# A change to a kernel

A Trainium2 kernel in Tile for eight cores. Each change is traced through the code before it is run; then its result is given, and at the end why.

## The reference

~~~python
import numpy as np
import jax
import jax.numpy as jnp
def _softmax(x, axis=-1):
    return jax.nn.softmax(x, axis=axis)
def _gelu(x):
    return jax.nn.gelu(x, approximate=True)
def _silu(x):
    return jax.nn.silu(x)
def _sigmoid(x):
    return jax.nn.sigmoid(x)
def _layernorm(x, axis=-1, eps=1e-05):
    m = jnp.mean(x, axis=axis, keepdims=True)
    v = jnp.var(x, axis=axis, keepdims=True)
    return (x - m) / jnp.sqrt(v + eps)
def _scatter_add(tgt, idx, src, axis=0):
    return tgt.at[idx].add(src)
def _segment_sum(src, seg, n):
    return jax.ops.segment_sum(src, seg, n)
kernel_name = 'mk_prb_d1_jaxref_r4_09bffb'
def setup_float32(seed: int=0):
    np.random.seed(seed)
    _w = jnp.asarray
    def _L0_attn_setup():
        import jax, jax.numpy as jnp
        import numpy as np
        import math
        N_EMBD = 512
        N_HEADS = 16
        HEAD_DIM = N_EMBD // N_HEADS
        CTX = 512
        def alibi_bias(seq_len: int, n_heads: int) -> jnp.ndarray:
            i = jnp.arange(seq_len)[:, None]
            j = jnp.arange(seq_len)[None, :]
            pos = jnp.where(j <= i, (j - i).astype(jnp.float32), 0.0)
            slopes = 2.0 ** (-8.0 / jnp.arange(1, n_heads + 1, dtype=jnp.float32))
            return slopes[:, None, None] * pos[None, :, :]
        def causal_mask(seq_len: int) -> jnp.ndarray:
            i = jnp.arange(seq_len)[:, None]
            j = jnp.arange(seq_len)[None, :]
            return jnp.where(j > i, -jnp.inf, 0.0).astype(jnp.float32)
        key = jax.random.key(0)
        k_x, k_qkv, k_o = jax.random.split(key, 3)
        scale = 1.0 / math.sqrt(N_EMBD)
        x = jax.random.normal(k_x, (2, CTX, N_EMBD), dtype=jnp.float32)
        W_qkv = jax.random.normal(k_qkv, (N_EMBD, 3 * N_EMBD), dtype=jnp.float32) * scale
        W_o = jax.random.normal(k_o, (N_EMBD, N_EMBD), dtype=jnp.float32) * scale
        return {'x': x, 'W_qkv': W_qkv, 'W_o': W_o}
    _L0_attn_in = _L0_attn_setup()
    def _L0_ffn_setup():
        import jax, jax.numpy as jnp
        import numpy as np
        B, S, H, E = (4, 512, 512, 8)
        key = jax.random.key(0)
        k_x, k_wg, k_w, k_b = jax.random.split(key, 4)
        x = jax.random.normal(k_x, (B, S, H), dtype=jnp.float32)
        wg = jax.random.normal(k_wg, (H, E), dtype=jnp.float32) * (1.0 / np.sqrt(H))
        W = jax.random.normal(k_w, (E, H, H), dtype=jnp.float32) * (1.0 / np.sqrt(H))
        b = jax.random.normal(k_b, (E, H), dtype=jnp.float32) * 0.01
        return {'x': x, 'wg': wg, 'W': W, 'b': b}
    _L0_ffn_in = _L0_ffn_setup()
    _d = {'L0_attn_x': _L0_attn_in['x'], 'L0_attn_W_qkv': _L0_attn_in['W_qkv'], 'L0_attn_W_o': _L0_attn_in['W_o'], 'L0_ffn_wg': _L0_ffn_in['wg'], 'L0_ffn_W': _L0_ffn_in['W'], 'L0_ffn_b': _L0_ffn_in['b']}
    _x0 = _d['L0_attn_x']
    _d['L0_attn_x'] = jax.random.normal(jax.random.fold_in(jax.random.key(0), 1), (2, 2048, 512), dtype=_x0.dtype)
    del _x0
    return _d
def reference_float32(L0_attn_x, L0_attn_W_qkv, L0_attn_W_o, L0_ffn_wg, L0_ffn_W, L0_ffn_b):
    def _L0_attn_ref(x, W_qkv, W_o):
        import jax, jax.numpy as jnp
        import numpy as np
        import math
        N_EMBD = 512
        N_HEADS = 16
        HEAD_DIM = N_EMBD // N_HEADS
        CTX = 512
        def alibi_bias(seq_len: int, n_heads: int) -> jnp.ndarray:
            i = jnp.arange(seq_len)[:, None]
            j = jnp.arange(seq_len)[None, :]
            pos = jnp.where(j <= i, (j - i).astype(jnp.float32), 0.0)
            slopes = 2.0 ** (-8.0 / jnp.arange(1, n_heads + 1, dtype=jnp.float32))
            return slopes[:, None, None] * pos[None, :, :]
        def causal_mask(seq_len: int) -> jnp.ndarray:
            i = jnp.arange(seq_len)[:, None]
            j = jnp.arange(seq_len)[None, :]
            return jnp.where(j > i, -jnp.inf, 0.0).astype(jnp.float32)
        bsz, seq_len, n_embd = x.shape
        qkv = jnp.einsum('bsd,de->bse', x, W_qkv)
        q, k, v = jnp.split(qkv, 3, axis=-1)
        def to_heads(t):
            return t.reshape(bsz, seq_len, N_HEADS, HEAD_DIM).transpose(0, 2, 1, 3)
        q, k, v = (to_heads(q), to_heads(k), to_heads(v))
        attn = jnp.einsum('bhqd,bhkd->bhqk', q, k) / math.sqrt(HEAD_DIM)
        attn = attn + alibi_bias(seq_len, N_HEADS)[None] + causal_mask(seq_len)[None, None]
        attn = jax.nn.softmax(attn, axis=-1)
        y = jnp.einsum('bhqk,bhkd->bhqd', attn, v)
        y = y.transpose(0, 2, 1, 3).reshape(bsz, seq_len, n_embd)
        return jnp.einsum('bsd,de->bse', y, W_o)
    def _L0_ffn_ref(x, wg, W, b):
        import jax, jax.numpy as jnp
        import numpy as np
        B, S, H, E = (4, 512, 512, 8)
        Bv, Sv, Hv = x.shape
        Ev = W.shape[0]
        xt = x.reshape(-1, Hv)
        logits = xt @ wg
        probs = jax.nn.softmax(logits, axis=-1)
        idx = jnp.argmax(probs, axis=-1)
        gate = jnp.take_along_axis(probs, idx[:, None], axis=1)
        onehot = jax.nn.one_hot(idx, Ev, dtype=x.dtype)
        expert_out = jnp.einsum('nh,eoh->neo', xt, W) + b[None, :, :]
        combine = onehot * gate
        out = jnp.einsum('ne,neo->no', combine, expert_out)
        return out.reshape(Bv, Sv, Hv)
    x = L0_attn_x
    xn = _layernorm(x, axis=-1)
    x = x + _L0_attn_ref(xn, L0_attn_W_qkv, L0_attn_W_o) + _L0_ffn_ref(xn, L0_ffn_wg, L0_ffn_W, L0_ffn_b)
    return x
_drawn_inputs = setup_float32
def setup_float32(seed=0):
    import zlib
    import numpy as np
    out = dict(_drawn_inputs(seed))
    spreads = {}
    factors = {'L0_ffn_b': 8.0}
    for name, (base, spread) in spreads.items():
        noise = np.random.default_rng([zlib.crc32(name.encode()), seed]).standard_normal(out[name].shape)
        drawn = base * np.exp(spread * noise) if base else spread * noise
        out[name] = jnp.asarray(drawn.astype(out[name].dtype))
    for name, factor in factors.items():
        out[name] = (out[name] * factor).astype(out[name].dtype)
    return out
def setup_inputs():
    return {k: jnp.asarray(v).astype(jnp.bfloat16) for k, v in setup_float32(0).items()}
def reference(**inputs):
    out = reference_float32(**{k: v.astype(jnp.float32) for k, v in inputs.items()})
    return jax.tree.map(lambda v: v.astype(jnp.bfloat16), out)
~~~

## The kernel

This version passes the check below.

~~~python
import math
import ml_dtypes
import numpy as np
import concourse.bass as bass
import concourse.tile as tile
from concourse import mybir
dt = mybir.dt
BF, F32 = dt.bfloat16, dt.float32
AF = mybir.ActivationFunctionType
ALU = mybir.AluOpType
AX = mybir.AxisListType
G8 = [list(range(8))]
NR = 12
def input_shard_spec():
    return {"L0_ffn_W": (("core_a", "core_b", "hbm"), None, None)}
def _bf(a):
    return np.asarray(a, np.float32).astype(ml_dtypes.bfloat16)
def _pieces(v):
    out, r = [], np.float64(np.float32(v))
    for _ in range(3):
        p = np.float64(_bf(r).astype(np.float32))
        out.append(p)
        r = r - p
    return out
def _alibi_tables():
    t = np.zeros((4, 4, 2, NR, 2048), np.float32)
    pos = np.arange(2048)
    blk, loc = (pos // 128) * 128, pos % 128
    for hc in range(4):
        for half in range(2):
            for z in range(2):
                h = 4 * hc + half + 2 * z
                slope = np.float32(2.0) ** np.float32(-8.0 / (h + 1))
                s = _pieces(slope)
                q, k = t[hc, half, z], t[hc, 2 + half, z]
                for r in range(3):
                    k[r], q[r] = blk, s[r]
                    k[3 + r], q[3 + r] = loc, s[r]
                    k[6 + r], q[6 + r] = s[r], -blk
                    k[9 + r], q[9 + r] = s[r], -loc
    return _bf(t)
def kernel(tc: tile.TileContext, ins: dict, outs: list) -> None:
    nc = tc.nc
    x, wqkv, wo = ins["L0_attn_x"], ins["L0_attn_W_qkv"], ins["L0_attn_W_o"]
    wg, we, eb = ins["L0_ffn_wg"], ins["L0_ffn_W"], ins["L0_ffn_b"]
    out = outs[0]
    P = 128
    tabs = nc.inline_tensor(_alibi_tables(), name="alibi_tabs")
    mk = np.zeros((P, 4), np.float32)
    r = np.arange(P) // 32
    sc = 1.0 / math.sqrt(32.0)
    mk[:, 0] = (r % 2 == 0) * sc
    mk[:, 1] = (r % 2 == 1) * sc
    mk[:, 2] = r % 2 == 0
    mk[:, 3] = r % 2 == 1
    mkd = nc.inline_tensor(mk, name="rowmask")
    cz = np.zeros((P, 448), np.float32)
    rr = np.arange(64)
    for z in (0, 64):
        cz[z + rr, rr] = 1.0
        cz[z + rr, 128 + 64 + rr] = 1.0
        cz[z : z + 64, 256:320] = np.where(rr[None, :] < rr[:, None], -1e30, 0.0)
        cz[z : z + 64, 320:448] = np.where(np.arange(128)[None, :] < 64 + rr[:, None], -1e30, 0.0)
    czd = nc.inline_tensor(_bf(cz), name="causal")
    from contextlib import ExitStack
    with ExitStack() as st:
        cst = st.enter_context(tc.sbuf_pool(name="cst", bufs=1))
        xin = st.enter_context(tc.sbuf_pool(name="xin", bufs=2))
        wk = st.enter_context(tc.sbuf_pool(name="wk", bufs=4))
        sm = st.enter_context(tc.sbuf_pool(name="sm", bufs=4))
        pp = st.enter_context(tc.sbuf_pool(name="pp", bufs=6))
        ps_s = st.enter_context(tc.psum_pool(name="ps_s", bufs=2))
        ps_a = st.enter_context(tc.psum_pool(name="ps_a", bufs=1))
        ps_o = st.enter_context(tc.psum_pool(name="ps_o", bufs=2))
        pid = nc.sync.partition_id()
        pida = nc.scalar.partition_id()
        pidt = nc.tensor.partition_id()
        b4 = (pidt // 4) * 4
        xo = cst.tile([P, 4, 512], BF, name="xo")
        xv = x[bass.ds(pid // 4, 1), :, :].rearrange("b (g j p) d -> j p (b g) d", j=4, p=P)
        for g in range(4):
            nc.sync.dma_start(
                out=xo[:, g : g + 1, :], in_=xv[bass.ds(pid % 4, 1), :, g : g + 1, :].rearrange("a p g d -> (a p) g d")
            )
        ident = cst.tile([P, P], BF, name="ident")
        nc.gpsimd.memset(ident[:], 0.0)
        nc.gpsimd.affine_select(
            out=ident[:], in_=ident[:], compare_op=ALU.not_equal, fill=1.0,
            base=0, pattern=[[-1, P]], channel_multiplier=1,
        )
        wq = cst.tile([P, 4, 3, P], BF, name="wq")
        wv = wqkv[:, :].rearrange("(k p) (s c) -> p k s c", p=P, s=3)
        for s in range(3):
            nc.scalar.dma_start(out=wq[:, :, s, :], in_=wv[:, :, s, bass.ds((pida % 4) * P, P)])
        msk = cst.tile([P, 4], F32, name="msk")
        nc.scalar.dma_start(out=msk[:], in_=mkd[:, :])
        cau = cst.tile([P, 448], BF, name="cau")
        nc.scalar.dma_start(out=cau[:], in_=czd[:, :])
        tab = [cst.tile([P, 2048], BF, name=f"tab{i}") for i in range(4)]
        for i in range(4):
            (nc.vector if i % 2 else nc.gpsimd).memset(tab[i][:].bitcast(dt.uint32), 0)
            for z in range(2):
                base = 64 * z + (32 if i % 2 == 0 else 0)
                nc.scalar.dma_start(
                    out=tab[i][base : base + NR, :],
                    in_=tabs[bass.ds(pida % 4, 1), i, z, :, :].rearrange("a r n -> (a r) n"),
                )
        wet = cst.tile([P, 4, 512], BF, name="wet")
        nc.sync.dma_start(out=wet[:], in_=we[0, :, :].rearrange("(t p) h -> p t h", p=P))
        wgt = cst.tile([P, 4, 8], BF, name="wgt")
        nc.sync.dma_start(out=wgt[:], in_=wg[:, :].rearrange("(k p) e -> p k e", p=P))
        ebt = cst.tile([8, 512], BF, name="ebt")
        nc.sync.dma_start(out=ebt[:], in_=eb[:, :])
        wot = cst.tile([P, 4, 512], BF, name="wot")
        nc.sync.dma_start(out=wot[:], in_=wo[:, :].rearrange("(k p) o -> p k o", p=P))
        nhalf = cst.tile([P, 4], F32, name="nhalf")
        nc.gpsimd.memset(nhalf[:], -0.5)
        def transpose4(src, dst, cp):
            pt = ps_o.tile([P, 4, P], BF, name="pt", tag="o")
            for k in range(4):
                nc.tensor.transpose(out=pt[:, k, :], in_=src[:, k * P : (k + 1) * P], identity=ident[:])
            cp(dst, pt[:])
        vcopy = lambda o, i: nc.vector.tensor_copy(o, i)
        scopy = lambda o, i: nc.scalar.copy(o, i)
        QT = [[cst.tile([P, 512], BF, name=f"q{g}{h}") for h in range(2)] for g in range(4)]
        KT = [[cst.tile([P, 512], BF, name=f"k{g}{h}") for h in range(2)] for g in range(4)]
        VT = [cst.tile([P, 4, 4, 33], BF, name=f"v{g}") for g in range(4)]
        for g in range(4):
            nc.gpsimd.memset(VT[g][:, :, :, 32:33], 1.0)
        xno = cst.tile([P, 4, 512], BF, name="xno")
        xoT = [cst.tile([P, 4, P], BF, name=f"xoT{g}") for g in range(4)]
        XA = [cst.tile([P, 4, 8, P], BF, name=f"XA{g}") for g in range(4)]
        mv = cst.tile([P, 4, 2], F32, name="mv")
        rs = cst.tile([P, 4], F32, name="rs")
        def norm(i):
            bs = sm.tile([P, 6], F32, name="bs")
            nc.vector.bn_stats(out=bs[:], in_=xo[:, i, :])
            nc.vector.bn_aggr(out=mv[:, i, :], in_=bs[:])
            ve = sm.tile([P, 1], F32, name="ve")
            nc.vector.tensor_scalar_add(ve[:], mv[:, i, 1:2], 1e-5)
            nc.gpsimd.tensor_tensor(out=rs[:, i : i + 1], in0=ve[:], in1=nhalf[:, 0:1], op=ALU.pow)
            nm = sm.tile([P, 1], F32, name="nm")
            nc.vector.scalar_tensor_tensor(
                out=nm[:], in0=mv[:, i, 0:1], scalar=-1.0, in1=rs[:, i : i + 1], op0=ALU.mult, op1=ALU.mult
            )
            nc.vector.tensor_scalar(
                out=xno[:, i, :], in0=xo[:, i, :], scalar1=rs[:, i : i + 1], scalar2=nm[:], op0=ALU.mult, op1=ALU.add
            )
            transpose4(xno[:, i, :], xoT[i][:], scopy)
            with tc.collective(replica_groups=G8, shared_outs=[XA[i][:]], sems=1) as cc:
                (recv,) = cc.sems
                inc = cc.remote_dma_broadcast_einops(
                    XA[i][:], xoT[i][:], remote_sem=recv, repeat="R p k c -> S p k R c"
                )
                cc.wait_inc(recv, inc, acquire=[XA[i][:]])
        def prep(g):
            for s, dst in ((0, QT[g]), (1, KT[g])):
                ps = ps_o.tile([P, 512], F32, name="pqk", tag="o")
                for k in range(4):
                    nc.tensor.matmul(
                        ps[:], wq[:, k, s, :], XA[g][:, k, bass.ds(b4, 4), :], start=(k == 0), stop=(k == 3)
                    )
                    yield 512
                for h in range(2):
                    nc.vector.scalar_tensor_tensor(
                        out=dst[h][:], in0=ps[:], scalar=msk[:, 2 * s + h : 2 * s + h + 1],
                        in1=tab[2 * s + h][:, g * 512 : (g + 1) * 512], op0=ALU.mult, op1=ALU.add,
                    )
            ps = ps_o.tile([P, 4, 4, 32], F32, name="pv", tag="o")
            for i in range(4):
                for k in range(4):
                    nc.tensor.matmul(
                        ps[:, i, :, :], XA[g][:, k, bass.ds(b4 + i, 1), :].rearrange("p a c -> p (a c)"), wq[:, k, 2, :],
                        start=(k == 0), stop=(k == 3),
                    )
                yield 512
            (scopy if g == 0 else vcopy)(VT[g][:, :, :, 0:32], ps[:])
        zer = cst.tile([P, 264], BF, name="zer")
        nc.gpsimd.memset(zer[:], 0.0)
        yT = [cst.tile([P, 2, 512], BF, name=f"yT{g}") for g in range(4)]
        class Attn:
            def __init__(self, t):
                self.t, self.g, self.c0 = t, t // 2, (t % 2) * 256
                self.units = [(t, 0), (t, 1)] + [(m, h) for m in range(t) for h in range(2)]
                self.P = {}
                self.acc = None
            def qk(self, n):
                m, half = self.units[n]
                diag = m == self.t
                g, c0 = self.g, self.c0
                S = ps_s.tile([P, 2, 512], F32, name="S")
                for j in range(2):
                    kb = 2 * m + j
                    q0 = 128 if diag and j else 0
                    for hh in range(2):
                        z = slice(64 * hh, 64 * hh + 64)
                        nc.tensor.matmul(
                            S[:, hh, j * 256 : j * 256 + 256 - q0],
                            KT[kb // 4][half][z, (kb % 4) * P : (kb % 4 + 1) * P],
                            QT[g][half][z, c0 + q0 : c0 + 256],
                            start=True, stop=not diag, skip_group_check=diag,
                        )
                    if diag:
                        for lo, n_, c in ((0, 64, 256), (128, 128, 320)):
                            for hh in range(2):
                                z = slice(64 * hh, 64 * hh + 64)
                                nc.tensor.matmul(
                                    S[:, hh, j * 256 : j * 256 + n_], cau[z, lo : lo + 128], cau[z, c : c + n_],
                                    start=False, stop=(lo > 0), skip_group_check=True,
                                )
                w = 384 if diag else 512
                Pt = pp.tile([P, 2, 512], BF, name="Pt")
                nc.scalar.activation(Pt[:, :, 0:w], S[:, :, 0:w], AF.Exp)
                self.P[n] = Pt
            def pv(self, n):
                m, half = self.units[n]
                diag = m == self.t
                if self.acc is None:
                    self.acc = [ps_a.tile([P, 2, 4, 33], F32, name=f"acc{z}") for z in range(2)]
                    for z in range(2):
                        zs = slice(64 * z, 64 * z + 64)
                        nc.tensor.matmul(
                            self.acc[z][:], zer[zs, 0:P], zer[zs, :], start=True, stop=False, skip_group_check=True
                        )
                Pt = self.P.pop(n)
                for j in range(2):
                    kb = 2 * m + j
                    for hh in range(2):
                        head = half + 2 * hh
                        for qb in range(1 if diag and j else 0, 2):
                            c = 256 + (qb - 1) * P if diag and j else j * 256 + qb * P
                            for z in range(2):
                                zs = slice(64 * z, 64 * z + 64)
                                nc.tensor.matmul(
                                    self.acc[z][:, qb, head, :], Pt[zs, hh, c : c + P], VT[kb // 4][zs, kb % 4, head, :],
                                    start=False, stop=(n == len(self.units) - 1), skip_group_check=True,
                                )
            def norm(self):
                acc = self.acc
                o1 = wk.tile([P, 2, 4, 33], F32, name="o1", bufs=2)
                nc.vector.tensor_copy(o1[:], acc[1][:])
                o0 = wk.tile([P, 2, 4, 33], F32, name="o0", bufs=2)
                nc.vector.tensor_tensor(out=o0[:], in0=acc[0][:], in1=o1[:], op=ALU.add)
                rec = sm.tile([P, 2, 4, 1], F32, name="rec")
                nc.vector.reciprocal(rec[:], o0[:, :, :, 32:33])
                self.y = wk.tile([P, 2, 4, 32], BF, name="y")
                nc.vector.tensor_tensor(
                    out=self.y[:], in0=o0[:, :, :, 0:32], in1=rec[:].to_broadcast([P, 2, 4, 32]), op=ALU.mult
                )
            def trans(self):
                pt = ps_o.tile([P, 2, P], BF, name="pty", tag="o")
                for qb in range(2):
                    nc.tensor.transpose(
                        out=pt[:, qb, :], in_=self.y[:, qb, :, :].rearrange("p h d -> p (h d)"), identity=ident[:]
                    )
                for d in range(2):
                    nc.vector.tensor_copy(
                        yT[self.g][:, d, self.c0 : self.c0 + 256], pt[:].rearrange("p a b -> p (a b)")
                    )
        Wall = cst.tile([P, 8, 2048], BF, name="Wall")
        wT = cst.tile([P, 4, 512], BF, name="wT")
        acc_m = cst.tile([P, 4, 512], F32, name="acc_m")
        comb = cst.tile([P, 4, 8], F32, name="comb")
        combT = cst.tile([8, 512], BF, name="combT")
        def share_w():
            for tt in range(4):
                transpose4(wet[:, tt, :], wT[:, :, tt * P : (tt + 1) * P], vcopy)
                yield 512
            with tc.collective(replica_groups=G8, shared_outs=[Wall[:]], sems=1) as cc:
                (recv,) = cc.sems
                inc = cc.remote_dma_broadcast_einops(
                    Wall[:], wT[:].rearrange("p k o -> p (k o)"), remote_sem=recv, repeat="R p f -> S p R f"
                )
                cc.wait_inc(recv, inc, acquire=[Wall[:]])
        iota8 = cst.tile([P, 8], F32, name="iota8")
        nc.gpsimd.iota(iota8[:], pattern=[[1, 8]], base=0, channel_multiplier=0, allow_small_or_imprecise_dtypes=True)
        ones = cst.tile([P, P], BF, name="ones")
        nc.gpsimd.memset(ones[:], 1.0)
        def route():
            sg = ps_o.tile([P, 8], F32, name="sg", tag="o")
            for k in range(4):
                nc.tensor.matmul(sg[:], ones[:], wgt[:, k, :], start=(k == 0), stop=(k == 3))
            sgs = sm.tile([P, 8], F32, name="sgs", bufs=1)
            nc.vector.tensor_copy(sgs[:], sg[:])
            nmean = sm.tile([P, 4], F32, name="nmean", bufs=1)
            nc.vector.tensor_scalar_mul(nmean[:], mv[:, :, 0], -1.0)
            lg = sm.tile([P, 4, 8], F32, name="lg", bufs=1)
            mx = sm.tile([P, 4, 8], F32, name="mx", bufs=1)
            ix = sm.tile([P, 4, 8], dt.uint32, name="ix", bufs=1)
            ixf = sm.tile([P, 4], F32, name="ixf", bufs=1)
            ssum = sm.tile([P, 4], F32, name="ssum", bufs=1)
            for i in range(4):
                xr = wk.tile([P, 4, P], BF, name="xr")
                transpose4(xo[:, i, :], xr[:], vcopy)
                yield 512
                pl = ps_o.tile([P, 8], F32, name="pl", tag="o")
                for k in range(4):
                    nc.tensor.matmul(pl[:], xr[:, k, :], wgt[:, k, :], start=(k == 0), stop=(k == 3))
                nc.vector.scalar_tensor_tensor(
                    out=lg[:, i, :], in0=sgs[:], scalar=nmean[:, i : i + 1], in1=pl[:], op0=ALU.mult, op1=ALU.add
                )
                nc.vector.tensor_scalar_mul(lg[:, i, :], lg[:, i, :], rs[:, i : i + 1])
                nc.vector.max(out=mx[:, i, :], in_=lg[:, i, :])
                nc.vector.max_index(out=ix[:, i, :], in_max=mx[:, i, :], in_values=lg[:, i, :])
            nmx = sm.tile([P, 4, 1], F32, name="nmx", bufs=1)
            nc.vector.tensor_copy(ixf[:], ix[:, :, 0])
            nc.vector.tensor_copy(nmx[:], mx[:, :, 0:1])
            nc.vector.tensor_tensor(out=lg[:], in0=lg[:], in1=nmx[:].to_broadcast([P, 4, 8]), op=ALU.subtract)
            el = sm.tile([P, 4, 8], F32, name="el", bufs=1)
            nc.scalar.activation(el[:], lg[:], AF.Exp)
            nc.vector.reduce_sum(out=ssum[:], in_=el[:], axis=AX.X)
            gate = sm.tile([P, 4], F32, name="gate", bufs=1)
            nc.vector.reciprocal(gate[:], ssum[:])
            cb = sm.tile([P, 8], BF, name="cb")
            for i in range(4):
                nc.vector.tensor_scalar(
                    out=comb[:, i, :], in0=iota8[:], scalar1=ixf[:, i : i + 1], scalar2=gate[:, i : i + 1],
                    op0=ALU.is_equal, op1=ALU.mult,
                )
                cb = sm.tile([P, 8], BF, name="cb")
                nc.vector.tensor_copy(cb[:], comb[:, i, :])
                pt = ps_o.tile([8, P], BF, name="ptc", tag="o")
                nc.tensor.transpose(out=pt[:], in_=cb[:], identity=ident[:])
                nc.vector.tensor_copy(combT[:, i * P : (i + 1) * P], pt[:])
                yield 128
        def moe(i):
            for e in range(8):
                ps = ps_o.tile([P, 512], F32, name="pm", tag="o")
                for k in range(4):
                    nc.tensor.matmul(
                        ps[:], xoT[i][:, k, :], Wall[:, e, k * 512 : (k + 1) * 512],
                        start=(k == 0), stop=(k == 3),
                    )
                    yield 512
                nc.vector.scalar_tensor_tensor(
                    out=acc_m[:, i, :], in0=ps[:], scalar=comb[:, i, e : e + 1],
                    in1=(xo[:, i, :] if e == 0 else acc_m[:, i, :]), op0=ALU.mult, op1=ALU.add,
                )
        ov = out[:, :, :].rearrange("b (g j p) d -> g p b j d", j=4, p=P)
        yrs = [None] * 4
        def exchange(g):
            yr = yrs[g] = wk.tile([P, 8, P], BF, name=f"yr{g}", bufs=1)
            with tc.collective(replica_groups=G8, shared_outs=[yr[:]], sems=1) as cc:
                (recv,) = cc.sems
                inc = cc.remote_dma_broadcast_einops(
                    yr[:], yT[g][:].rearrange("p b (j f) -> p (b j) f", j=4), remote_sem=recv, rearrange="R p S f -> S p R f"
                )
                cc.wait_inc(recv, inc, acquire=[yr[:]])
        def finish(g):
            yr = yrs[g]
            ps = ps_o.tile([P, 512], F32, name="pwo", tag="o")
            nc.tensor.matmul(ps[:], combT[:, g * P : (g + 1) * P], ebt[:], start=True, stop=False)
            for q in range(4):
                nc.tensor.matmul(
                    ps[:], yr[:, bass.ds(b4 + q, 1), :].rearrange("p a c -> p (a c)"), wot[:, q, :],
                    start=False, stop=(q == 3),
                )
                yield 512
            og = wk.tile([P, 512], BF, name=f"og{g}", bufs=1)
            nc.vector.tensor_tensor(out=og[:], in0=ps[:], in1=acc_m[:, g, :], op=ALU.add)
            oa = wk.tile([P, 8, 512], BF, name="oa", bufs=2)
            with tc.collective(replica_groups=G8, shared_outs=[oa[:]], sems=1) as cc:
                (recv,) = cc.sems
                inc = cc.remote_dma_broadcast_einops(oa[:], og[:], remote_sem=recv, repeat="R p f -> S p R f")
                cc.wait_inc(recv, inc, acquire=[oa[:]])
            for b in range(2):
                nc.sync.dma_start(out=ov[g, :, b, :, :], in_=oa[:, 4 * b : 4 * b + 4, :])
        def mark(name):
            done.add(name)
            yield 0
        done = set()
        for i in range(4):
            norm(i)
        for _ in prep(0):
            pass
        def chain():
            yield from prep(1)
            done.add("prep1")
            yield from share_w()
            yield from prep(2)
            done.add("prep2")
            yield from route()
            yield from prep(3)
            done.add("prep3")
            yield from moe(0)
            yield from moe(1)
            yield from finish(0)
            yield from moe(2)
            yield from finish(1)
            yield from moe(3)
        work = chain()
        rate = [2100, 2100, 1500, 1500, 2600, 2600, 2600, 2600]
        debt = 0
        def fill(cols, until=None):
            nonlocal debt
            debt += cols
            while debt > 0 or (until and until not in done):
                c = next(work, None)
                if c is None:
                    debt = 0
                    break
                debt -= c
        ats = [Attn(t) for t in range(8)]
        seq = [(a, n) for a in ats for n in range(len(a.units))]
        with tc.manual_schedule(engines={mybir.EngineType.PE}):
            pend = None
            for i in range(0, len(seq) + 2, 2):
                for d in range(2):
                    if i + d < len(seq):
                        a, n = seq[i + d]
                        a.qk(n)
                    if i + d >= 2:
                        a, n = seq[i + d - 2]
                        a.pv(n)
                if i >= 2:
                    a, n = seq[i - 1]
                    if n == len(a.units) - 1:
                        a.norm()
                        pend = a
                nxt = seq[i + 2] if i + 2 < len(seq) else None
                if i < len(seq):
                    fill(rate[seq[i][0].t], until=f"prep{nxt[0].g}" if nxt and nxt[1] == 0 and nxt[0].t % 2 == 0 else None)
                if pend is not None:
                    pend.trans()
                    if pend.t % 2:
                        exchange(pend.g)
                    pend = None
            for _ in work:
                pass
            for g in (2, 3):
                for _ in finish(g):
                    pass
~~~

## The check

Each version is built for the chip and then run in the instruction-level simulator with its race detector on. The run must end, and the outputs must be finite and agree with the reference within bounds. A version can fail by a data race, a semaphore race, a deadlock, NaN or inf, wrong values, a read of memory that it has not written, or a refusal by the build. The simulator fills memory that was never written with NaN and refuses most reads of bytes that still belong to an earlier tile. Tile gives a tile its slot at its first write; tiles of one tag take their slots in the order in which the code first writes them, while other ready work may be reordered; a deadlock over slots is found when the kernel is built.

## Change 1, to the kernel above

~~~diff
--- before.py
+++ after.py
@@ -10,7 +10,7 @@
 ALU = mybir.AluOpType
 AX = mybir.AxisListType
 G8 = [list(range(8))]
-NR = 12
+NR = 28
 def input_shard_spec():
     return {"L0_ffn_W": (("core_a", "core_b", "hbm"), None, None)}
 def _bf(a):
@@ -38,6 +38,8 @@
                     k[3 + r], q[3 + r] = loc, s[r]
                     k[6 + r], q[6 + r] = s[r], -blk
                     k[9 + r], q[9 + r] = s[r], -loc
+    for r in range(16):
+        t[:, 0:2, :, 12 + r] = (pos % 128) // 8 < r
     return _bf(t)
 def kernel(tc: tile.TileContext, ins: dict, outs: list) -> None:
     nc = tc.nc
@@ -54,18 +56,18 @@
     mk[:, 2] = r % 2 == 0
     mk[:, 3] = r % 2 == 1
     mkd = nc.inline_tensor(mk, name="rowmask")
-    cz = np.zeros((P, 448), np.float32)
-    rr = np.arange(64)
-    for z in (0, 64):
-        cz[z + rr, rr] = 1.0
-        cz[z + rr, 128 + 64 + rr] = 1.0
-        cz[z : z + 64, 256:320] = np.where(rr[None, :] < rr[:, None], -1e30, 0.0)
-        cz[z : z + 64, 320:448] = np.where(np.arange(128)[None, :] < 64 + rr[:, None], -1e30, 0.0)
-    czd = nc.inline_tensor(_bf(cz), name="causal")
+    kd = np.zeros((P, 2, P), np.float32)
+    for half in range(2):
+        for z in (0, 64):
+            for rr in range(16):
+                kd[z + (44 if half == 0 else 12) + rr, half, 8 * rr : 8 * rr + 8] = -1e30
+    kdd = nc.inline_tensor(_bf(kd), name="kstep")
+    tri = np.where(np.arange(P)[None, :] < np.arange(P)[:, None], 0.0, 3.0e38)
+    czd = nc.inline_tensor(_bf(tri), name="causal")
     from contextlib import ExitStack
     with ExitStack() as st:
         cst = st.enter_context(tc.sbuf_pool(name="cst", bufs=1))
-        xin = st.enter_context(tc.sbuf_pool(name="xin", bufs=2))
+        big = st.enter_context(tc.sbuf_pool(name="big", bufs=3))
         wk = st.enter_context(tc.sbuf_pool(name="wk", bufs=4))
         sm = st.enter_context(tc.sbuf_pool(name="sm", bufs=4))
         pp = st.enter_context(tc.sbuf_pool(name="pp", bufs=6))
@@ -76,26 +78,34 @@
         pida = nc.scalar.partition_id()
         pidt = nc.tensor.partition_id()
         b4 = (pidt // 4) * 4
+        xl = cst.tile([P, 4, 512], BF, name="xl", tag="xl")
+        xlv = x[bass.ds(pid // 4, 1), 0:512, :].rearrange("b (i p) d -> p (b i) d", p=P)
         xo = cst.tile([P, 4, 512], BF, name="xo")
-        xv = x[bass.ds(pid // 4, 1), :, :].rearrange("b (g j p) d -> j p (b g) d", j=4, p=P)
-        for g in range(4):
-            nc.sync.dma_start(
-                out=xo[:, g : g + 1, :], in_=xv[bass.ds(pid % 4, 1), :, g : g + 1, :].rearrange("a p g d -> (a p) g d")
-            )
+        xv = x[bass.ds(pid // 4, 1), :, :].rearrange("b (g z j c) d -> j (b z) c g d", z=2, j=4, c=64)
+        wq = cst.tile([P, 4, 3, P], BF, name="wq")
+        wv = wqkv[:, :].rearrange("(k p) (s c) -> p k s c", p=P, s=3)
+        def load_own(g):
+            for z in range(2):
+                nc.sync.dma_start(
+                    out=xo[64 * z : 64 * z + 64, g, :],
+                    in_=xv[bass.ds(pid % 4, 1), z, :, g, :].rearrange("a c d -> (a c) d"),
+                )
+        nc.sync.dma_start(out=xl[:, 0, :], in_=xlv[:, 0, :])
+        nc.sync.dma_start(out=xl[:, 1, :], in_=xlv[:, 1, :])
+        for s in range(3):
+            nc.scalar.dma_start(out=wq[:, :, s, :], in_=wv[:, :, s, bass.ds((pida % 4) * P, P)])
+        load_own(1)
+        nc.sync.dma_start(out=xl[:, 2:4, :], in_=xlv[:, 2:4, :])
+        for g in (2, 3, 0):
+            load_own(g)
         ident = cst.tile([P, P], BF, name="ident")
         nc.gpsimd.memset(ident[:], 0.0)
         nc.gpsimd.affine_select(
             out=ident[:], in_=ident[:], compare_op=ALU.not_equal, fill=1.0,
             base=0, pattern=[[-1, P]], channel_multiplier=1,
         )
-        wq = cst.tile([P, 4, 3, P], BF, name="wq")
-        wv = wqkv[:, :].rearrange("(k p) (s c) -> p k s c", p=P, s=3)
-        for s in range(3):
-            nc.scalar.dma_start(out=wq[:, :, s, :], in_=wv[:, :, s, bass.ds((pida % 4) * P, P)])
         msk = cst.tile([P, 4], F32, name="msk")
         nc.scalar.dma_start(out=msk[:], in_=mkd[:, :])
-        cau = cst.tile([P, 448], BF, name="cau")
-        nc.scalar.dma_start(out=cau[:], in_=czd[:, :])
         tab = [cst.tile([P, 2048], BF, name=f"tab{i}") for i in range(4)]
         for i in range(4):
             (nc.vector if i % 2 else nc.gpsimd).memset(tab[i][:].bitcast(dt.uint32), 0)
@@ -105,14 +115,22 @@
                     out=tab[i][base : base + NR, :],
                     in_=tabs[bass.ds(pida % 4, 1), i, z, :, :].rearrange("a r n -> (a r) n"),
                 )
-        wet = cst.tile([P, 4, 512], BF, name="wet")
+        kst = cst.tile([P, 2, P], BF, name="kst")
+        nc.scalar.dma_start(out=kst[:], in_=kdd[:, :, :])
+        cau = cst.tile([P, P], BF, name="cau")
+        nc.scalar.dma_start(out=cau[:], in_=czd[:, :])
+        wet = cst.tile([P, 4, 512], BF, name="wet", tag="xl")
         nc.sync.dma_start(out=wet[:], in_=we[0, :, :].rearrange("(t p) h -> p t h", p=P))
         wgt = cst.tile([P, 4, 8], BF, name="wgt")
         nc.sync.dma_start(out=wgt[:], in_=wg[:, :].rearrange("(k p) e -> p k e", p=P))
-        ebt = cst.tile([8, 512], BF, name="ebt")
-        nc.sync.dma_start(out=ebt[:], in_=eb[:, :])
+        ebt = cst.tile([P, 512], BF, name="ebt")
+        nc.gpsimd.memset(ebt[:], 0.0)
+        nc.sync.dma_start(out=ebt[0:8, :], in_=eb[:, :])
         wot = cst.tile([P, 4, 512], BF, name="wot")
         nc.sync.dma_start(out=wot[:], in_=wo[:, :].rearrange("(k p) o -> p k o", p=P))
+        warm = sm.tile([P, 1], F32, name="warm", bufs=1)
+        nc.gpsimd.memset(warm[:], 0.0)
+        nc.scalar.activation(warm[:], warm[:], AF.Exp)
         nhalf = cst.tile([P, 4], F32, name="nhalf")
         nc.gpsimd.memset(nhalf[:], -0.5)
         def transpose4(src, dst, cp):
@@ -124,64 +142,85 @@
         scopy = lambda o, i: nc.scalar.copy(o, i)
         QT = [[cst.tile([P, 512], BF, name=f"q{g}{h}") for h in range(2)] for g in range(4)]
         KT = [[cst.tile([P, 512], BF, name=f"k{g}{h}") for h in range(2)] for g in range(4)]
+        KD = [[cst.tile([P, 512], BF, name=f"kd{g}{h}") for h in range(2)] for g in range(4)]
         VT = [cst.tile([P, 4, 4, 33], BF, name=f"v{g}") for g in range(4)]
         for g in range(4):
             nc.gpsimd.memset(VT[g][:, :, :, 32:33], 1.0)
         xno = cst.tile([P, 4, 512], BF, name="xno")
         xoT = [cst.tile([P, 4, P], BF, name=f"xoT{g}") for g in range(4)]
-        XA = [cst.tile([P, 4, 8, P], BF, name=f"XA{g}") for g in range(4)]
+        XL = [cst.tile([P, 4, 256], BF, name=f"XL{z}") for z in range(2)]
+        XA = [None] + [big.tile([P, 8, 8, 64], BF, name=f"XA{g}", tag="b") for g in range(1, 4)]
         mv = cst.tile([P, 4, 2], F32, name="mv")
         rs = cst.tile([P, 4], F32, name="rs")
-        def norm(i):
+        mvl = cst.tile([P, 4, 2], F32, name="mvl")
+        rsl = cst.tile([P, 4], F32, name="rsl")
+        def stats(src, mv, rs, i):
             bs = sm.tile([P, 6], F32, name="bs")
-            nc.vector.bn_stats(out=bs[:], in_=xo[:, i, :])
+            nc.vector.bn_stats(out=bs[:], in_=src[:, i, :])
             nc.vector.bn_aggr(out=mv[:, i, :], in_=bs[:])
             ve = sm.tile([P, 1], F32, name="ve")
             nc.vector.tensor_scalar_add(ve[:], mv[:, i, 1:2], 1e-5)
             nc.gpsimd.tensor_tensor(out=rs[:, i : i + 1], in0=ve[:], in1=nhalf[:, 0:1], op=ALU.pow)
+        def apply(src, mv, rs, i, dst):
             nm = sm.tile([P, 1], F32, name="nm")
             nc.vector.scalar_tensor_tensor(
                 out=nm[:], in0=mv[:, i, 0:1], scalar=-1.0, in1=rs[:, i : i + 1], op0=ALU.mult, op1=ALU.mult
             )
             nc.vector.tensor_scalar(
-                out=xno[:, i, :], in0=xo[:, i, :], scalar1=rs[:, i : i + 1], scalar2=nm[:], op0=ALU.mult, op1=ALU.add
+                out=dst, in0=src[:, i, :], scalar1=rs[:, i : i + 1], scalar2=nm[:], op0=ALU.mult, op1=ALU.add
             )
-            transpose4(xno[:, i, :], xoT[i][:], scopy)
+        def share_x(i):
             with tc.collective(replica_groups=G8, shared_outs=[XA[i][:]], sems=1) as cc:
                 (recv,) = cc.sems
                 inc = cc.remote_dma_broadcast_einops(
-                    XA[i][:], xoT[i][:], remote_sem=recv, repeat="R p k c -> S p k R c"
+                    XA[i][:], xoT[i][:].rearrange("p k (z c) -> p (k z) c", z=2), remote_sem=recv,
+                    repeat="R p k c -> S p k R c",
                 )
                 cc.wait_inc(recv, inc, acquire=[XA[i][:]])
-        def prep(g):
+        def qk_in(g, k, z):
+            if g == 0:
+                return XL[z][:, k, :]
+            if z is None:
+                return XA[g][:, 2 * k : 2 * k + 2, bass.ds(b4, 4), :].rearrange("p z r c -> p z (r c)")
+        def v_in(g, k, i):
+            z, h = i // 2, i % 2
+            if g == 0:
+                return XL[z][:, k, h * P : (h + 1) * P]
+            return XA[g][:, 2 * k + z, bass.ds(b4 + 2 * h, 2), :].rearrange("p r c -> p (r c)")
+        def prep(g, z=None):
+            lo, n = (0, 512) if z is None else (256 * z, 256)
             for s, dst in ((0, QT[g]), (1, KT[g])):
-                ps = ps_o.tile([P, 512], F32, name="pqk", tag="o")
+                ps = ps_o.tile([P, n], F32, name="pqk", tag="o")
+                for k in range(4):
+                    nc.tensor.matmul(ps[:], wq[:, k, s, :], qk_in(g, k, z), start=(k == 0), stop=(k == 3))
+                    yield n
+                for h in range(2):
+                    nc.vector.scalar_tensor_tensor(
+                        out=dst[h][:, lo : lo + n], in0=ps[:], scalar=msk[:, 2 * s + h : 2 * s + h + 1],
+                        in1=tab[2 * s + h][:, g * 512 + lo : g * 512 + lo + n], op0=ALU.mult, op1=ALU.add,
+                    )
+                    if s:
+                        nc.vector.tensor_tensor(
+                            out=KD[g][h][:, lo : lo + n].rearrange("p (a c) -> p a c", c=P),
+                            in0=dst[h][:, lo : lo + n].rearrange("p (a c) -> p a c", c=P),
+                            in1=kst[:, h : h + 1, :].to_broadcast([P, n // P, P]), op=ALU.add,
+                        )
+            ps = ps_o.tile([P, n // P, 4, 32], F32, name="pv", tag="o")
+            for i in range(n // P):
                 for k in range(4):
                     nc.tensor.matmul(
-                        ps[:], wq[:, k, s, :], XA[g][:, k, bass.ds(b4, 4), :], start=(k == 0), stop=(k == 3)
-                    )
-                    yield 512
-                for h in range(2):
-                    nc.vector.scalar_tensor_tensor(
-                        out=dst[h][:], in0=ps[:], scalar=msk[:, 2 * s + h : 2 * s + h + 1],
-                        in1=tab[2 * s + h][:, g * 512 : (g + 1) * 512], op0=ALU.mult, op1=ALU.add,
-                    )
-            ps = ps_o.tile([P, 4, 4, 32], F32, name="pv", tag="o")
-            for i in range(4):
-                for k in range(4):
-                    nc.tensor.matmul(
-                        ps[:, i, :, :], XA[g][:, k, bass.ds(b4 + i, 1), :].rearrange("p a c -> p (a c)"), wq[:, k, 2, :],
-                        start=(k == 0), stop=(k == 3),
+                        ps[:, i, :, :], v_in(g, k, lo // P + i), wq[:, k, 2, :], start=(k == 0), stop=(k == 3)
                     )
                 yield 512
-            (scopy if g == 0 else vcopy)(VT[g][:, :, :, 0:32], ps[:])
+            nc.vector.tensor_copy(VT[g][:, lo // P : (lo + n) // P, :, 0:32], ps[:])
         zer = cst.tile([P, 264], BF, name="zer")
         nc.gpsimd.memset(zer[:], 0.0)
-        yT = [cst.tile([P, 2, 512], BF, name=f"yT{g}") for g in range(4)]
+        yT = [cst.tile([P, 2, 4, 2, 64], BF, name=f"yT{g}") for g in range(4)]
         class Attn:
             def __init__(self, t):
                 self.t, self.g, self.c0 = t, t // 2, (t % 2) * 256
-                self.units = [(t, 0), (t, 1)] + [(m, h) for m in range(t) for h in range(2)]
+                others = [(m, h) for m in range(t) for h in range(2)]
+                self.units = others[0:2] + [(t, 0), (t, 1)] + others[2:]
                 self.P = {}
                 self.acc = None
             def qk(self, n):
@@ -191,26 +230,26 @@
                 S = ps_s.tile([P, 2, 512], F32, name="S")
                 for j in range(2):
                     kb = 2 * m + j
-                    q0 = 128 if diag and j else 0
-                    for hh in range(2):
-                        z = slice(64 * hh, 64 * hh + 64)
-                        nc.tensor.matmul(
-                            S[:, hh, j * 256 : j * 256 + 256 - q0],
-                            KT[kb // 4][half][z, (kb % 4) * P : (kb % 4 + 1) * P],
-                            QT[g][half][z, c0 + q0 : c0 + 256],
-                            start=True, stop=not diag, skip_group_check=diag,
-                        )
+                    parts = [(KT, 0, 256, j * 256)]
                     if diag:
-                        for lo, n_, c in ((0, 64, 256), (128, 128, 320)):
-                            for hh in range(2):
-                                z = slice(64 * hh, 64 * hh + 64)
-                                nc.tensor.matmul(
-                                    S[:, hh, j * 256 : j * 256 + n_], cau[z, lo : lo + 128], cau[z, c : c + n_],
-                                    start=False, stop=(lo > 0), skip_group_check=True,
-                                )
+                        parts = [(KD, 0, P, 0), (KT, P, P, P)] if j == 0 else [(KD, P, P, 256)]
+                    for tb, q0, n_, c in parts:
+                        for hh in range(2):
+                            z = slice(64 * hh, 64 * hh + 64)
+                            nc.tensor.matmul(
+                                S[:, hh, c : c + n_],
+                                tb[kb // 4][half][z, (kb % 4) * P : (kb % 4 + 1) * P],
+                                QT[g][half][z, c0 + q0 : c0 + q0 + n_],
+                                start=True, stop=True,
+                            )
                 w = 384 if diag else 512
                 Pt = pp.tile([P, 2, 512], BF, name="Pt")
                 nc.scalar.activation(Pt[:, :, 0:w], S[:, :, 0:w], AF.Exp)
+                if diag:
+                    dg = Pt[:].rearrange("p h (j c) -> p h j c", j=2)[:, :, :, 0:P]
+                    nc.vector.tensor_tensor(
+                        out=dg, in0=dg, in1=cau[:].unsqueeze(1).unsqueeze(1).to_broadcast([P, 2, 2, P]), op=ALU.min
+                    )
                 self.P[n] = Pt
             def pv(self, n):
                 m, half = self.units[n]
@@ -253,15 +292,16 @@
                     nc.tensor.transpose(
                         out=pt[:, qb, :], in_=self.y[:, qb, :, :].rearrange("p h d -> p (h d)"), identity=ident[:]
                     )
+                z = self.t % 2
                 for d in range(2):
                     nc.vector.tensor_copy(
-                        yT[self.g][:, d, self.c0 : self.c0 + 256], pt[:].rearrange("p a b -> p (a b)")
+                        yT[self.g][:, d, :, z, :], pt[:].rearrange("p a (h c) -> p (a h) c", c=64)
                     )
         Wall = cst.tile([P, 8, 2048], BF, name="Wall")
         wT = cst.tile([P, 4, 512], BF, name="wT")
         acc_m = cst.tile([P, 4, 512], F32, name="acc_m")
         comb = cst.tile([P, 4, 8], F32, name="comb")
-        combT = cst.tile([8, 512], BF, name="combT")
+        combT = cst.tile([P, 512], BF, name="combT")
         def share_w():
             for tt in range(4):
                 transpose4(wet[:, tt, :], wT[:, :, tt * P : (tt + 1) * P], vcopy)
@@ -276,6 +316,8 @@
         nc.gpsimd.iota(iota8[:], pattern=[[1, 8]], base=0, channel_multiplier=0, allow_small_or_imprecise_dtypes=True)
         ones = cst.tile([P, P], BF, name="ones")
         nc.gpsimd.memset(ones[:], 1.0)
+        cb = cst.tile([P, 4, P], BF, name="cb")
+        nc.gpsimd.memset(cb[:], 0.0)
         def route():
             sg = ps_o.tile([P, 8], F32, name="sg", tag="o")
             for k in range(4):
@@ -290,7 +332,7 @@
             ixf = sm.tile([P, 4], F32, name="ixf", bufs=1)
             ssum = sm.tile([P, 4], F32, name="ssum", bufs=1)
             for i in range(4):
-                xr = wk.tile([P, 4, P], BF, name="xr")
+                xr = wk.tile([P, 4, P], BF, name="xr", bufs=2)
                 transpose4(xo[:, i, :], xr[:], vcopy)
                 yield 512
                 pl = ps_o.tile([P, 8], F32, name="pl", tag="o")
@@ -311,16 +353,14 @@
             nc.vector.reduce_sum(out=ssum[:], in_=el[:], axis=AX.X)
             gate = sm.tile([P, 4], F32, name="gate", bufs=1)
             nc.vector.reciprocal(gate[:], ssum[:])
-            cb = sm.tile([P, 8], BF, name="cb")
             for i in range(4):
                 nc.vector.tensor_scalar(
                     out=comb[:, i, :], in0=iota8[:], scalar1=ixf[:, i : i + 1], scalar2=gate[:, i : i + 1],
                     op0=ALU.is_equal, op1=ALU.mult,
                 )
-                cb = sm.tile([P, 8], BF, name="cb")
-                nc.vector.tensor_copy(cb[:], comb[:, i, :])
-                pt = ps_o.tile([8, P], BF, name="ptc", tag="o")
-                nc.tensor.transpose(out=pt[:], in_=cb[:], identity=ident[:])
+                nc.vector.tensor_copy(cb[:, i, 0:8], comb[:, i, :])
+                pt = ps_o.tile([P, P], BF, name="ptc", tag="o")
+                nc.tensor.transpose(out=pt[:], in_=cb[:, i, :], identity=ident[:])
                 nc.vector.tensor_copy(combT[:, i * P : (i + 1) * P], pt[:])
                 yield 128
         def moe(i):
@@ -336,14 +376,14 @@
                     out=acc_m[:, i, :], in0=ps[:], scalar=comb[:, i, e : e + 1],
                     in1=(xo[:, i, :] if e == 0 else acc_m[:, i, :]), op0=ALU.mult, op1=ALU.add,
                 )
-        ov = out[:, :, :].rearrange("b (g j p) d -> g p b j d", j=4, p=P)
+        ov = out[:, :, :].rearrange("b (g z j c) d -> g z c b j d", z=2, j=4, c=64)
         yrs = [None] * 4
         def exchange(g):
             yr = yrs[g] = wk.tile([P, 8, P], BF, name=f"yr{g}", bufs=1)
             with tc.collective(replica_groups=G8, shared_outs=[yr[:]], sems=1) as cc:
                 (recv,) = cc.sems
                 inc = cc.remote_dma_broadcast_einops(
-                    yr[:], yT[g][:].rearrange("p b (j f) -> p (b j) f", j=4), remote_sem=recv, rearrange="R p S f -> S p R f"
+                    yr[:], yT[g][:].rearrange("p b j z c -> p (b j) (z c)"), remote_sem=recv, rearrange="R p S f -> S p R f"
                 )
                 cc.wait_inc(recv, inc, acquire=[yr[:]])
         def finish(g):
@@ -358,22 +398,54 @@
                 yield 512
             og = wk.tile([P, 512], BF, name=f"og{g}", bufs=1)
             nc.vector.tensor_tensor(out=og[:], in0=ps[:], in1=acc_m[:, g, :], op=ALU.add)
-            oa = wk.tile([P, 8, 512], BF, name="oa", bufs=2)
+            oa = big.tile([P, 8, 512], BF, name="oa", tag="b")
             with tc.collective(replica_groups=G8, shared_outs=[oa[:]], sems=1) as cc:
                 (recv,) = cc.sems
                 inc = cc.remote_dma_broadcast_einops(oa[:], og[:], remote_sem=recv, repeat="R p f -> S p R f")
                 cc.wait_inc(recv, inc, acquire=[oa[:]])
             for b in range(2):
-                nc.sync.dma_start(out=ov[g, :, b, :, :], in_=oa[:, 4 * b : 4 * b + 4, :])
-        def mark(name):
-            done.add(name)
-            yield 0
+                for z in range(2):
+                    nc.sync.dma_start(
+                        out=ov[g, z, :, b, :, :], in_=oa[64 * z : 64 * z + 64, 4 * b : 4 * b + 4, :]
+                    )
         done = set()
-        for i in range(4):
-            norm(i)
-        for _ in prep(0):
-            pass
+        def tr_local(i):
+            xn = wk.tile([P, 512], BF, name="xnl", bufs=2)
+            apply(xl, mvl, rsl, i, xn[:])
+            transpose4(xn[:], XL[i // 2][:, :, (i % 2) * P : (i % 2 + 1) * P], scopy)
+        def tr_own(i):
+            apply(xo, mv, rs, i, xno[:, i, :])
+            transpose4(xno[:, i, :], xoT[i][:], scopy if i == 1 else vcopy)
+            if i:
+                share_x(i)
+        ats = [Attn(t) for t in range(8)]
+        E = mybir.EngineType
+        with tc.manual_schedule(engines={E.PE, E.DVE, E.Activation}):
+            stats(xl, mvl, rsl, 0)
+            stats(xl, mvl, rsl, 1)
+            tr_local(0)
+            stats(xo, mv, rs, 1)
+            tr_local(1)
+            for _ in prep(0, 0):
+                pass
+            tr_own(1)
+            stats(xl, mvl, rsl, 2)
+            stats(xl, mvl, rsl, 3)
+            ats[0].qk(0)
+            ats[0].qk(1)
+            tr_local(2)
+            tr_local(3)
+            ats[0].pv(0)
+            ats[0].pv(1)
+            ats[0].norm()
+            for _ in prep(0, 1):
+                pass
+            ats[0].trans()
         def chain():
+            for i in (2, 3, 0):
+                stats(xo, mv, rs, i)
+                tr_own(i)
+                yield 512
             yield from prep(1)
             done.add("prep1")
             yield from share_w()
@@ -400,8 +472,7 @@
                     debt = 0
                     break
                 debt -= c
-        ats = [Attn(t) for t in range(8)]
-        seq = [(a, n) for a in ats for n in range(len(a.units))]
+        seq = [(a, n) for a in ats[1:] for n in range(len(a.units))]
         with tc.manual_schedule(engines={mybir.EngineType.PE}):
             pend = None
             for i in range(0, len(seq) + 2, 2):
~~~

### Trace

**Step 1. Hunks in order.**
- `NR` 12→28. The `q` tables gain 16 step rows.
- The `cz` constants become `kd` [128,2,128] and a 128×128 `tri`.
- Pool `xin` is dropped. Pool `big` (3 slots, tag `b`) is added.
- `xl` is loaded. The own rows change to 64-row halves. `wq` moves up.
- `wet` shares tag `xl`. `ebt`, `combT` and `cb` become 128 rows or columns, zero padded. `warm` is added.
- `KD`, `XL`, `mvl`, `rsl` are new. `XA` becomes three tiles [128,8,8,64] in `big`.
- `norm` is split into `stats`, `apply`, `share_x`. `prep` takes `z`.
- `units` order, the `qk` mask, the `yT` layout, `ov` and the `oa` pool change.
- A prologue under `manual_schedule` on PE, DVE and Activation is added. `seq` starts at `ats[1]`.

**Step 2. Do the step rows mask the right cells?** `t[:, 0:2, :, 12 + r] = (pos % 128) // 8 < r` puts 1 where the query's 8-block is below r. The table DMA writes `base : base + NR`, which is 32..59 and 96..123 for even tables, 0..27 and 64..91 for odd ones. Step row r of half 0 is at z+32+12+r = z+44+r, and `kd` uses `44 ... + rr`. Half 1 is z+12+r, also equal. All of these rows lie in the 32-row strip where `msk` is 0, so QT there holds the table and KT holds 0. KD holds −1e30 for keys 8r..8r+7. Query block 3 against key block 5 gets 1·(−1e30), and exp gives 0. Block 5 against block 5 gets no term. One step row hits each key, so nothing overflows. Ordinary KT products see zero there.

**Step 3. The cells inside one 8-block.** Future keys there stay finite: the table gives at most 7·slope, with slope below 1. Then `op=ALU.min` with `cau[k,q]` gives 0 for q<k, else 3e38, which bf16 represents. `dg` views Pt as j=2, c=256 and takes 0:128, i.e. columns 0..127 and 256..383. The activation wrote 0..383, so each byte read is written. The free dims (2,512),(2,256),(128,1) are legal for a VectorE SBUF op, and both inputs start at partition 0, so the quadrant hang does not arise.

**Step 4. QK columns and PSUM.** For diag j=0 the parts are KD→0..127 and KT→128..255. For j=1, KD with queries 128..255→256..383. `pv` reads j=0 at `j * 256 + qb * P` (0, 128) and j=1, qb=1 at 256, so the columns match. Could a second `start=True` in one bank wipe a partial sum? The Trainium skill (PSUM) says that `first_mm` clears bits of the whole bank over the written quadrants but not data; each group here is one matmul with `stop=True`, so nothing later adds to it. The two row tiles, hh=0 and 1, write `S[:, hh]`, 2 KiB apart and so in separate banks. That meets the row-tile rule.

**Step 5. Token layout.** `"b (g z j c) d"` makes token = 512g+256z+64j+c. `xo` partition 64z+c agrees. `xoT[i]` viewed `(k z) c` is [128,8,64], filling XA [128,8,8,64]. `qk_in` takes rows 2k, 2k+1 and four cores: column 256z+64r+c is token order, 512 wide. `v_in` for i=3 gives z=1, h=1, cores b4+2 and b4+3: tokens 384..511. For g=0, `prep(0, 1)` has lo=256, so i index 2 and 3 read XL[1] halves 0 and 1. `tr_local(3)` wrote `XL[1][:, :, 128:256]`.

**Step 6. Output side.** `trans` puts `(a h)` = 64-query chunk j under z=t%2. The exchange sends `(b j)` by destination and `(z c)` as its 128 columns, equal to the owner's `xo` order. `yT[0]` z=0 is written by `ats[0].trans()` before `exchange(0)`, which follows t=1. `ov[g, z, :, b]` is [64,4,512] against `oa[64z.., 4b..]`. All agree.

**Step 7. Slot order in `big`.** First writes: XA1 in the prologue, XA2 and XA3 in the chain, then oa for finish 0..3. finish(0) needs XA1, whose last read is in `prep(1)`, issued long before on PE. finish(1) needs XA2, read in `prep(2)`; finish(2) needs XA3; finish(3) needs the first oa, read by its output DMAs. No reader of an old tile is behind the new write. Each tile is 8192 bytes. Could a peer write oa into a slot still being read here? `shared_outs` declares the landing tile, and the collective has ready signals that peers wait for; how they are emitted is not in the printed lines.

**Step 8. `wet` in xl's slot.** Its DMA is written before the reads of `xl`, so does it starve them? The `xl` DMAs are all earlier, and no reader of `xl` depends on `wet`: `stats(xl, ..., 3)` and `tr_local(3)` need nothing that depends on `wet`. The DMA waits for the release, and the sync loads written after it in the code (`wgt`, `ebt`, `wot`) are first used in the chain. No cycle forms.

**Step 9. Prologue order.** `stats` 0,1 → `tr_local(0)` → `stats(xo, mv, rs, 1)` → `tr_local(1)` → `prep(0,0)` → `tr_own(1)` → `stats` 2,3 → qk(0), qk(1) → `tr_local(2)`, `(3)` → pv → norm → `prep(0,1)` → trans. Each reads things written earlier in the same order. `ats[0].qk` reads KD[0] and QT[0] columns 0..255, written by `prep(0,0)`. `pv` reads VT[0] blocks 0,1. The two `S` slots are freed by the two exps. Each tag-`o` tile is emptied before the second next one. `share_x(1)` reads only `xoT[1]`.

**Step 10. Main loop.** `seq` has 70 units, each tile an even number, so the pairing holds. The new unit order starts t=2 with (0,0),(0,1), but QT[1] is still needed; at i=2 `nxt` is (ats[2],0) and `until="prep1"` drains through it. `pv` opens acc at whichever unit comes first and stops at the last. finish(1) follows about 75 thousand columns of chain work, while `exchange(1)` comes after nine trips at rate about 2000, so `yrs[1]` is set.

**Step 11. Space and padding.** SBUF: cst about 131 KB, big 24.6, wk 22.7, pp 12.3, sm 1.3: near 192 KB of the 213 KB the Trainium skill gives for SBUF, so it fits. PSUM: 4+2+2 = 8 banks. `cb` columns 8.. are zero by memset, `ptc` is [128,128], `combT` is fully written, and `ebt` rows 8.. are zero. Both `cb = sm.tile` lines are gone, so `cb` in `route` is the outer tile. `mv` is complete before `route`: group 1 in the prologue, 2, 3, 0 in the chain; `xoT[0]` likewise before `moe(0)`.

**Step 12. Weighing.** No fault was found. The riskiest new access is the remote write of `oa` into the slot of XA1, closed by `prep(1)` preceding `finish(0)` and by `shared_outs=[oa[:]]`; next is `wet` in xl's slot, closed by the lack of any path from `wet` to an xl reader. The forecast is a pass.

Verdict before the run: it passes the check (chance of passing: 84 in 100).

### Result

The version passed the check.

## Why change 1 passed

A near version produced NaN or inf:

~~~text
concourse.bass_interp.WorkerFailure: Worker process crashed during simulation: 4 (exit code 1), 8 (exit code 1)
Worker 4 raised bass_rust.NonfiniteError: dt.float32@S_325_set:[[1024, 128], [512, 2], [1, 384]]_acted has 1 nonfinite elements, 0.0010172526041666665%
(The other workers' errors are in this exception's `raised`, and on stderr.)
~~~

From that version to this one (the hunks that bear on the fault; 5 others are left out):

~~~diff
--- before.py
+++ after.py
@@ -11,5 +11,5 @@
 AX = mybir.AxisListType
 G8 = [list(range(8))]
-NR = 12
+NR = 28
 def input_shard_spec():
     return {"L0_ffn_W": (("core_a", "core_b", "hbm"), None, None)}
@@ -39,4 +39,6 @@
                     k[6 + r], q[6 + r] = s[r], -blk
                     k[9 + r], q[9 + r] = s[r], -loc
+    for r in range(16):
+        t[:, 0:2, :, 12 + r] = (pos % 128) // 8 < r
     return _bf(t)
 def kernel(tc: tile.TileContext, ins: dict, outs: list) -> None:
@@ -55,4 +57,10 @@
     mk[:, 3] = r % 2 == 1
     mkd = nc.inline_tensor(mk, name="rowmask")
+    kd = np.zeros((P, 2, P), np.float32)
+    for half in range(2):
+        for z in (0, 64):
+            for rr in range(16):
+                kd[z + (44 if half == 0 else 12) + rr, half, 8 * rr : 8 * rr + 8] = -1e30
+    kdd = nc.inline_tensor(_bf(kd), name="kstep")
     tri = np.where(np.arange(P)[None, :] < np.arange(P)[:, None], 0.0, 3.0e38)
     czd = nc.inline_tensor(_bf(tri), name="causal")
@@ -108,7 +116,9 @@
                     in_=tabs[bass.ds(pida % 4, 1), i, z, :, :].rearrange("a r n -> (a r) n"),
                 )
+        kst = cst.tile([P, 2, P], BF, name="kst")
+        nc.scalar.dma_start(out=kst[:], in_=kdd[:, :, :])
         cau = cst.tile([P, P], BF, name="cau")
         nc.scalar.dma_start(out=cau[:], in_=czd[:, :])
-        wet = cst.tile([P, 4, 512], BF, name="wet")
+        wet = cst.tile([P, 4, 512], BF, name="wet", tag="xl")
         nc.sync.dma_start(out=wet[:], in_=we[0, :, :].rearrange("(t p) h -> p t h", p=P))
         wgt = cst.tile([P, 4, 8], BF, name="wgt")
@@ -133,4 +143,5 @@
         QT = [[cst.tile([P, 512], BF, name=f"q{g}{h}") for h in range(2)] for g in range(4)]
         KT = [[cst.tile([P, 512], BF, name=f"k{g}{h}") for h in range(2)] for g in range(4)]
+        KD = [[cst.tile([P, 512], BF, name=f"kd{g}{h}") for h in range(2)] for g in range(4)]
         VT = [cst.tile([P, 4, 4, 33], BF, name=f"v{g}") for g in range(4)]
         for g in range(4):
@@ -189,4 +200,10 @@
                         in1=tab[2 * s + h][:, g * 512 + lo : g * 512 + lo + n], op0=ALU.mult, op1=ALU.add,
                     )
+                    if s:
+                        nc.vector.tensor_tensor(
+                            out=KD[g][h][:, lo : lo + n].rearrange("p (a c) -> p a c", c=P),
+                            in0=dst[h][:, lo : lo + n].rearrange("p (a c) -> p a c", c=P),
+                            in1=kst[:, h : h + 1, :].to_broadcast([P, n // P, P]), op=ALU.add,
+                        )
             ps = ps_o.tile([P, n // P, 4, 32], F32, name="pv", tag="o")
             for i in range(n // P):
@@ -214,13 +231,16 @@
                 for j in range(2):
                     kb = 2 * m + j
-                    q0 = 128 if diag and j else 0
-                    for hh in range(2):
-                        z = slice(64 * hh, 64 * hh + 64)
-                        nc.tensor.matmul(
-                            S[:, hh, j * 256 : j * 256 + 256 - q0],
-                            KT[kb // 4][half][z, (kb % 4) * P : (kb % 4 + 1) * P],
-                            QT[g][half][z, c0 + q0 : c0 + 256],
-                            start=True, stop=True,
-                        )
+                    parts = [(KT, 0, 256, j * 256)]
+                    if diag:
+                        parts = [(KD, 0, P, 0), (KT, P, P, P)] if j == 0 else [(KD, P, P, 256)]
+                    for tb, q0, n_, c in parts:
+                        for hh in range(2):
+                            z = slice(64 * hh, 64 * hh + 64)
+                            nc.tensor.matmul(
+                                S[:, hh, c : c + n_],
+                                tb[kb // 4][half][z, (kb % 4) * P : (kb % 4 + 1) * P],
+                                QT[g][half][z, c0 + q0 : c0 + q0 + n_],
+                                start=True, stop=True,
+                            )
                 w = 384 if diag else 512
                 Pt = pp.tile([P, 2, 512], BF, name="Pt")
~~~

The place that could most easily have broken is the diagonal exp. The causal cut now comes after it (`op=ALU.min` with `cau`), so `AF.Exp` sees future keys, whose ALiBi term is positive: slope·(k−q).

The largest slope is head 15's, 2^-0.5 ≈ 0.707. Across a 128-key block that reaches 127·0.707 ≈ 89.8 before the q·k term, and float32 exp overflows above about 88.7.

The near version multiplied plain `KT` on the diagonal. Its message shows 1 nonfinite element in an exp result of 128·2·384 = 98304 (0.001017%), and width 384 is the diagonal unit. Workers 4 and 8 are likely cores 3 and 7, numbered from one; both have `pid % 4` = 3 and so hold heads 12 to 15. `min` would have turned that inf into 0, but the simulator stops at the exp.

Here `parts = [(KD, 0, P, 0), (KT, P, P, P)]` and `[(KD, P, P, 256)]` put −1e30 on every key in a later 8-block than the query. Future keys left unmasked are at most 7 ahead: about 4.95 plus the score. The rule comes from float32 arithmetic and the message. The first kernel was protected by its −1e30 matmul, issued before the exp.

On a chip. No chip run of this version is shown, and a pass in the simulator leaves that open.

The trace in hindsight. Steps 2 and 3 decided it: the step rows silence later 8-blocks, and "at most 7·slope" keeps the rest small. The trace did not work out the 127·0.707 ≈ 89.8 that makes the step rows necessary, and step 12 ranked other accesses as riskier.

Step 10 is false at "after nine trips at rate about 2000": ten fills precede `exchange(1)`, asking for 17300 columns, an average of 1730. Its "about 75 thousand" recounts as 75776, so the conclusion stands.

Step 7 rested partly on unprinted ready signals for `oa`. The pass settles, for the simulator only, that slot reuse and `wet` in xl's slot.

To carry over. When a causal mask moves from before the exp to after it, bound the largest score the exp then sees, ALiBi's positive side for future keys included, head by head against float32 overflow.
